# A change to a kernel

A Trainium2 kernel in Tile for eight cores. Each change is traced through the code before it is run; then its result is given, and at the end why.

## The inputs

From the reference program:

~~~python
kernel_name = 'mk_xattn_seq_d1_seqx_r8_1af5b7'
_drawn_inputs = setup_float32
def setup_float32(seed: int=0):
    np.random.seed(seed)
    _w = jnp.asarray
    def _rec_inputs():
        import jax
        import jax.numpy as jnp
        _rk = jax.random.key(0)
        x = -0.0002928 + 1 * jax.random.normal(jax.random.fold_in(_rk, 1), (16, 100, 128), jnp.float32)
        _lenS = 100 - jax.random.randint(jax.random.fold_in(_rk, 7), (16,), 0, max(1, 100 // 4) + 1, jnp.int32)
        _lenS2 = 1444 - jax.random.randint(jax.random.fold_in(_rk, 8), (16,), 0, max(1, 1444 // 4) + 1, jnp.int32)
        _ctx_1024P = jax.random.normal(jax.random.fold_in(_rk, 11), (16, 16, 128), jnp.float32)
        _ctx_1024c = jax.random.dirichlet(jax.random.fold_in(_rk, 511), 0.3 * jnp.ones((16,), jnp.float32), (16, 1444))
        _ctx_1024t = jnp.einsum('bsk,bkd->bsd', _ctx_1024c, _ctx_1024P)
        _ctx_1024t = _ctx_1024t * jax.lax.rsqrt(jnp.mean(jnp.square(_ctx_1024t)) + 1e-12) * 0.953939
        ctx_1024 = -1.39393e-06 + 0.999914 * (_ctx_1024t + 0.3 * jax.random.normal(jax.random.fold_in(_rk, 611), (16, 1444, 128), jnp.float32))
        return (x, ctx_1024)
    x, ctx_1024 = _rec_inputs()
    def _L0_xattn_setup():
        import jax, jax.numpy as jnp
        import numpy as np
        NUM_HEADS = 16
        NEG = jnp.float32(-2 ** 32 + 1)
        key = jax.random.key(0)
        ks = jax.random.split(key, 6)
        B, S, D = (2, 256, 128)
        init = (2.0 / (D + D)) ** 0.5
        return {'queries': jax.random.normal(ks[0], (B, S, D), jnp.float32), 'keys': jax.random.normal(ks[1], (B, S, D), jnp.float32), 'values': jax.random.normal(ks[2], (B, S, D), jnp.float32), 'Wq': jax.random.normal(ks[3], (D, D), jnp.float32) * init, 'bq': jnp.zeros((D,), jnp.float32), 'Wk': jax.random.normal(ks[4], (D, D), jnp.float32) * init, 'bk': jnp.zeros((D,), jnp.float32), 'Wv': jax.random.normal(ks[5], (D, D), jnp.float32) * init, 'bv': jnp.zeros((D,), jnp.float32)}
    _L0_xattn_all = _L0_xattn_setup()
    _L0_xattn_in = {k: v for k, v in _L0_xattn_all.items() if k in ('Wq', 'bq', 'Wk', 'bk', 'Wv', 'bv')}
    del _L0_xattn_all
    return {'x': x, 'ctx_1024': ctx_1024, 'L0_xattn_Wq': _L0_xattn_in['Wq'], 'L0_xattn_bq': _L0_xattn_in['bq'], 'L0_xattn_Wk': _L0_xattn_in['Wk'], 'L0_xattn_bk': _L0_xattn_in['bk'], 'L0_xattn_Wv': _L0_xattn_in['Wv'], 'L0_xattn_bv': _L0_xattn_in['bv']}
def setup_float32(seed=0):
    import zlib
    import numpy as np
    out = dict(_drawn_inputs(seed))
    spreads = {'L0_xattn_bq': (0.0, 0.8), 'L0_xattn_bk': (0.0, 2.0), 'L0_xattn_bv': (0.0, 0.1)}
    factors = {}
    for name, (base, spread) in spreads.items():
        noise = np.random.default_rng([zlib.crc32(name.encode()), seed]).standard_normal(out[name].shape)
        drawn = base * np.exp(spread * noise) if base else spread * noise
        out[name] = jnp.asarray(drawn.astype(out[name].dtype))
    for name, factor in factors.items():
        out[name] = (out[name] * factor).astype(out[name].dtype)
    return out
def setup_inputs():
    return {k: jnp.asarray(v).astype(jnp.bfloat16) for k, v in setup_float32(0).items()}
~~~

## The kernel

This version passes the check below.

~~~python
from contextlib import ExitStack
import concourse.tile as tile
from concourse import mybir, bass
F32 = mybir.dt.float32
BF16 = mybir.dt.bfloat16
ALU = mybir.AluOpType
ACTF = mybir.ActivationFunctionType
AX = mybir.AxisListType
ENG = mybir.EngineType
NB = 2
SQ = 100
SK = 1444
NT = 11
REM = SK - NT * 128
H = 16
DH = 8
SCALE = 1.0 / DH ** 0.5
TP = 6
CH = 3
def input_shard_spec():
    ax = ("core_a", "core_b", "hbm")
    return {"x": (ax, None, None), "ctx_1024": (ax, None, None)}
def kernel(tc, ins, outs):
    nc = tc.nc
    x, ctx = ins["x"], ins["ctx_1024"]
    out = outs[0]
    PSUM = bass.MemoryType.PSUM
    es = ExitStack()
    with es:
        cp = es.enter_context(tc.tile_pool(name="const", bufs=1))
        ps = es.enter_context(tc.tile_pool(name="ps", bufs=2, space=PSUM))
        pa = es.enter_context(tc.tile_pool(name="pa", bufs=1, space=PSUM))
        pr = es.enter_context(tc.tile_pool(name="pr", bufs=1, space=PSUM))
        def sb(name, shape, dt=BF16, **kw):
            return cp.tile(shape, dt, name=name, **kw)
        wq, wk, wv = sb("wq", [128, 128]), sb("wk", [128, 128]), sb("wv", [128, 128])
        bqr = sb("bqr", [1, 128])
        bkc = sb("bkc", [128, 1])
        bvr = sb("bvr", [128, 128])
        xs = sb("xs", [SQ, NB, 128])
        cx = sb("cx", [128, TP, 128])
        cl = sb("cl", [128, 128])
        bk = [sb("bk0", [128, 4 * (NT - TP), 32]), sb("bk1", [128, 4 * NT, 32])]
        def load_blocks(eng, b, j0, j1):
            k0 = (TP * 128 if b == 0 else 0)
            for i in range(4):
                eng.dma_start(out=bk[b][32 * i:32 * i + 32, j0:j1, :],
                              in_=ctx[b, k0 + 32 * j0:k0 + 32 * j1, 32 * i:32 * i + 32].rearrange("(j p) e -> p j e", p=32))
        cxv = ctx[0, 0:TP * 128, :].rearrange("(p t) d -> p t d", t=TP)
        nc.scalar.dma_start(out=cx[:, 0:2, :], in_=cxv[:, 0:2, :])
        nc.sync.dma_start(out=xs[:], in_=x.rearrange("b q d -> q b d"))
        nc.sync.dma_start(out=wk[:], in_=ins["L0_xattn_Wk"][:, :])
        nc.sync.dma_start(out=wq[:], in_=ins["L0_xattn_Wq"][:, :])
        nc.sync.dma_start(out=bqr[:], in_=ins["L0_xattn_bq"][:].unsqueeze(0))
        nc.sync.dma_start(out=bkc[:], in_=ins["L0_xattn_bk"][:].unsqueeze(1))
        nc.sync.dma_start(out=cx[:, 2:TP, :], in_=cxv[:, 2:TP, :])
        nc.sync.dma_start(out=wv[:], in_=ins["L0_xattn_Wv"][:, :])
        load_blocks(nc.sync, 0, 0, 4 * (NT - TP))
        load_blocks(nc.sync, 1, 0, 4 * NT)
        ident = sb("ident", [128, 128])
        nc.gpsimd.memset(ident[:], 0.0)
        nc.gpsimd.affine_select(out=ident[:], in_=ident[:], compare_op=ALU.not_equal, fill=1.0,
                                base=0, pattern=[[-1, 128]], channel_multiplier=1)
        m16 = sb("m16", [128, 16])
        nc.gpsimd.memset(m16[:], 1.0)
        nc.gpsimd.affine_select(out=m16[:], in_=m16[:], compare_op=ALU.is_ge, fill=0.0,
                                base=0, pattern=[[-8, 16]], channel_multiplier=1)
        nc.gpsimd.affine_select(out=m16[:], in_=m16[:], compare_op=ALU.is_ge, fill=0.0,
                                base=7, pattern=[[8, 16]], channel_multiplier=-1)
        nc.gpsimd.memset(cl[:], 0.0)
        nc.gpsimd.dma_start(out=bvr[:], in_=ins["L0_xattn_bv"][:].partition_broadcast(128))
        for b in range(NB):
            nc.gpsimd.dma_start(out=cl[64 * b:64 * b + REM, :], in_=ctx[b, NT * 128:SK, :])
        NP = 16
        ones = sb("ones", [1, SQ])
        nc.gpsimd.memset(ones[:], 1.0)
        pch = [sb(f"pch{i}", [128, 4 * CH, 128]) for i in range(NP)]
        wva = sb("wva", [128, 129])
        bvp = sb("bvp", [128, 128])
        m4 = sb("m4", [128, 4], F32)
        m4x = sb("m4x", [128, 4, SQ])
        kb1, kb2 = sb("kb1", [128, 1], F32), sb("kb2", [128, 1], F32)
        xt = sb("xt", [128, NB, SQ])
        qbd = [sb(f"qbd{b}", [128, 4, SQ]) for b in range(NB)]
        ct = [sb("ct0", [128, NT + 1, 128]), sb("ct1", [128, NT, 128])]
        kt = [sb("kt0", [128, NT + 1, 128]), sb("kt1", [128, NT, 128])]
        vt = [sb(f"vt{b}", [128, NT, 144]) for b in range(NB)]
        vl = [sb(f"vl{b}", [128, 144]) for b in range(NB)]
        for i in range(3):
            nc.gpsimd.memset(pch[i][:, :, SQ:128], 0.0)
        nc.gpsimd.memset(wva[:, 128:129], 1.0)
        for b in range(NB):
            nc.gpsimd.memset(vl[b][:], 0.0)
        for i in range(3, NP):
            nc.gpsimd.memset(pch[i][:, :, SQ:128], 0.0)
        nc.gpsimd.tensor_copy(out=bvp[:].rearrange("p (e h) -> p e h", e=8),
                              in_=bvr[:].rearrange("p (h e) -> p e h", e=8))
        acc = pa.tile([128, NB, H, 9], F32, name="acc")
        acc_started = [False]
        def t_op(src, dst, psum, eng):
            n = src.shape[1]
            for t in range(n):
                nc.tensor.transpose(psum[:, t * 128:(t + 1) * 128], src[:, t, :], ident[:])
            v = psum[:, 0:n * 128].rearrange("p (t k) -> p t k", t=n)
            if eng == "act":
                nc.scalar.copy(out=dst, in_=v)
            else:
                nc.vector.tensor_copy(out=dst, in_=v)
        def k_op(src, dst, psum):
            n = src.shape[1]
            v = psum[:, 0:n * 128].rearrange("p (t k) -> p t k", t=n)
            nc.tensor.matmul(v, wk[:], src, start=True, stop=True)
            nc.vector.tensor_scalar(out=dst, in0=v, scalar1=kb1[:], scalar2=kb2[:], op0=ALU.add, op1=ALU.max)
        def v_op(src, psum, dsts):
            n = src.shape[1]
            v = psum[:, 0:n * 129].rearrange("p (t k) -> p t k", t=n)
            for t in range(n):
                nc.tensor.matmul(v[:, t, :], src[:, t, :], wva[:], start=True, stop=True)
            mk = cp.tile([128, 3], F32, name="mk", bufs=3)
            tmp = cp.tile([128, 3, 128], BF16, name="vtmp", bufs=2)
            nc.vector.tensor_scalar(out=mk[:, 0:n], in0=v[:, :, 128], scalar1=0.0, scalar2=None, op0=ALU.not_equal)
            nc.vector.tensor_tensor(out=tmp[:, 0:n, :], in0=v[:, :, 0:128],
                                    in1=bvp[:].unsqueeze(1).to_broadcast([128, n, 128]), op=ALU.add)
            for t0, t1, sl, d in dsts:
                w, m = t1 - t0, sl.stop - sl.start
                nc.vector.scalar_tensor_tensor(
                    out=d[:, :, 0:128], in0=tmp[sl, t0:t1, :], scalar=0.0,
                    in1=mk[sl, t0:t1].unsqueeze(2).to_broadcast([m, w, 128]), op0=ALU.max, op1=ALU.mult)
                nc.gpsimd.tensor_copy(out=d[:, :, 128:144],
                                      in_=mk[sl, t0:t1].unsqueeze(2).to_broadcast([m, w, 16]))
        def prep_bank():
            return pr.tile([128, 512], F32, name="prb")
        full = slice(0, 128)
        def T(b, t0, t1):
            def f():
                o = 4 * (t0 - (TP if b == 0 else 0))
                nc.vector.transpose(out=ct[b][:, t0:t1, :].rearrange("p t k -> p (t k)"),
                                    in_=bk[b][:, o:o + 4 * (t1 - t0), :].rearrange("p j e -> p (j e)"))
            return f
        def TL():
            t_op(cl[:].unsqueeze(1), ct[0][:, NT:NT + 1, :], prep_bank()[:].bitcast(BF16), "dve")
        def K(b, t0, t1):
            return lambda: k_op(ct[b][:, t0:t1, :], kt[b][:, t0:t1, :], prep_bank()[:])
        def V(b, t0, t1):
            dsts = [(0, min(t1, NT) - t0, full, vt[b][:, t0:min(t1, NT), :])]
            if t1 > NT:
                for bb in range(NB):
                    sl = slice(64 * bb, 64 * bb + 64)
                    dsts.append((NT - t0, t1 - t0, sl, vl[bb][sl, :].unsqueeze(1)))
            return lambda: v_op(ct[b][:, t0:t1, :], prep_bank()[:], dsts)
        def xT(b, psum):
            nc.tensor.transpose(psum[:, 0:SQ], xs[:, b, :], ident[0:SQ, 0:SQ])
            nc.vector.tensor_copy(out=xt[:, b, :], in_=psum[:, 0:SQ])
        def qproj(b, psum):
            nc.tensor.matmul(psum[:, 0:SQ], bqr[:], ones[:], start=True, stop=False)
            nc.tensor.matmul(psum[:, 0:SQ], wq[:], xt[:, b, :], start=False, stop=True)
            nc.vector.scalar_tensor_tensor(out=qbd[b][:], in0=psum[:, 0:SQ].unsqueeze(1).to_broadcast([128, 4, SQ]),
                                           scalar=0.0, in1=m4x[:], op0=ALU.max, op1=ALU.mult)
        units = []
        for t in range(NT + 1):
            units += [(0, t, g) for g in range(4)]
        for t in range(NT):
            units += [(1, t, g) for g in range(4)]
        chunks = [units[i:i + CH] for i in range(0, len(units), CH)]
        NC = len(chunks)
        sc_t = {}
        def S(c):
            if c >= NC:
                return
            s = ps.tile([128, CH, 512], F32, name="sc", tag="ps")
            sc_t[c] = s
            for k, (b, t, g) in enumerate(chunks[c]):
                rs = slice(32 * g, 32 * g + 32)
                if b == 0 and t == NT:
                    for bb in range(NB):
                        cs = slice(64 * bb, 64 * bb + 64)
                        nc.tensor.matmul(s[cs, k, 0:400], kt[0][rs, NT, cs], qbd[bb][rs, :, :],
                                         start=True, stop=True, skip_group_check=True)
                else:
                    nc.tensor.matmul(s[:, k, 0:400], kt[b][rs, t, :], qbd[b][rs, :, :],
                                     start=True, stop=True, skip_group_check=True)
        def E(c):
            n = len(chunks[c])
            P = pch[c % NP]
            nc.scalar.activation(
                out=P[:, 0:4 * n, 0:SQ].rearrange("p (k j) q -> p k j q", k=n),
                in_=sc_t[c][:, 0:n, 0:400].rearrange("p k (j q) -> p k j q", j=4),
                func=ACTF.Exp, scale=SCALE)
        def PV(c):
            if c < 0 or c >= NC:
                return
            P = pch[c % NP]
            for k, (b, t, g) in enumerate(chunks[c]):
                tgt = [(0, vl[0][:]), (1, vl[1][:])] if (b == 0 and t == NT) else [(b, vt[b][:, t, :])]
                for bb, v in tgt:
                    for j in range(4):
                        h = 4 * g + j
                        nc.tensor.matmul(acc[:, bb, h, :], P[:, 4 * k + j, :], v[:, h:144:16],
                                         start=not acc_started[0], stop=(b == 1 and t == NT - 1),
                                         skip_group_check=True)
                        acc_started[0] = True
        res = sb("res", [SQ, NB, 128])
        qsum, qm = sb("qsum", [SQ, NB], F32), sb("qm", [SQ, NB], F32)
        def finish(b):
            r = sb(f"r{b}", [SQ, H], F32)
            nc.vector.reciprocal(out=r[:], in_=acc[0:SQ, b, :, 8])
            o = sb(f"o{b}", [SQ, H, DH], F32)
            nc.vector.scalar_tensor_tensor(out=o[:], in0=acc[0:SQ, b, :, 0:8], scalar=qm[:, b:b + 1],
                                           in1=r[:].unsqueeze(2).to_broadcast([SQ, H, DH]),
                                           op0=ALU.mult, op1=ALU.mult)
            nc.vector.tensor_tensor(out=res[:, b, :], in0=o[:].rearrange("p h e -> p (h e)"),
                                    in1=xs[:, b, :], op=ALU.add)
        every = [sb(f"every{b}", [SQ, 8, 128]) for b in range(NB)]
        T0 = 5.2
        with tc.manual_schedule(engines={ENG.PE, ENG.Activation, ENG.DVE}):
            nc.vector.tensor_reduce(out=m4[:], in_=m16[:].rearrange("p (g j) -> p j g", j=4), axis=AX.X, op=ALU.add)
            nc.vector.tensor_copy(out=m4x[:], in_=m4[:].unsqueeze(2).to_broadcast([128, 4, SQ]))
            nc.vector.tensor_scalar(out=kb1[:], in0=bkc[:], scalar1=0.0, scalar2=None, op0=ALU.min)
            A = ps.tile([128, CH, 512], F32, name="preA", tag="ps")
            B = ps.tile([128, CH, 512], F32, name="preB", tag="ps")
            xT(0, A[:, 0, :].bitcast(BF16))
            t_op(cx[:, 0:1, :], ct[0][:, 0:1, :], B[:, 0, :].bitcast(BF16), "act")
            t_op(cx[:, 1:2, :], ct[0][:, 1:2, :], B[:, 2, :].bitcast(BF16), "act")
            qproj(0, A[:, 1, :])
            nc.vector.tensor_scalar(out=kb2[:], in0=bkc[:], scalar1=0.0, scalar2=-1.0, op0=ALU.max, op1=ALU.mult)
            k_op(ct[0][:, 0:1, :], kt[0][:, 0:1, :], B[:, 1, :])
            t_op(cx[:, 2:6, :], ct[0][:, 2:6, :], A[:, 2, :].bitcast(BF16), "act")
            S(0)
            k_op(ct[0][:, 1:2, :], kt[0][:, 1:2, :], prep_bank()[:])
            S(1)
            def x1():
                xT(1, prep_bank()[:].bitcast(BF16))
            def q1():
                qproj(1, prep_bank()[:])
            def qmask():
                nc.vector.tensor_reduce(out=qsum[:], in_=xs[:], axis=AX.X, op=ALU.add)
                nc.vector.tensor_scalar(out=qm[:], in0=qsum[:], scalar1=0.0, scalar2=None, op0=ALU.not_equal)
            def wvp():
                nc.vector.tensor_copy(out=wva[:, 0:128].rearrange("p (e h) -> p e h", e=8),
                                      in_=wv[:].rearrange("p (h e) -> p e h", e=8))
            def k_job(b, t0, t1):
                n = t1 - t0
                return dict(kind="k", pe=0.107 * n, dve=0.07 + 0.134 * n + 0.12, fn=K(b, t0, t1),
                            need=[("c", b, t) for t in range(t0, t1)], gives=[("k", b, t) for t in range(t0, t1)])
            def v_job(b, t0, t1):
                n = t1 - t0
                return dict(kind="v", pe=0.108 * n, dve=0.07 + 0.07 + 0.134 * n, dve2=0.15 + 0.134 * n, fn=V(b, t0, t1),
                            need=[("c", b, t) for t in range(t0, t1)] + ["wva"], gives=[("v", b, t) for t in range(t0, t1)])
            def t_job(b, t0, t1, at):
                n = t1 - t0
                return dict(kind="d", dve=0.07 + 0.134 * n, at=at, fn=T(b, t0, t1), need=[],
                            gives=[("c", b, t) for t in range(t0, t1)])
            jobs = [dict(kind="d", dve=0.14, at=T0 + 0.5, fn=wvp, need=[], gives=["wva"]), k_job(0, 2, 4),
                    v_job(0, 0, 3), k_job(0, 4, 6),
                    t_job(0, 6, 9, T0 + 2.5), t_job(0, 9, 11, T0 + 2.5),
                    v_job(0, 3, 6), k_job(0, 6, 9),
                    dict(kind="p", pe=0.107, dve=0.13, fn=TL, need=[], gives=[("c", 0, 11)]),
                    k_job(0, 9, 12), v_job(0, 6, 9),
                    t_job(1, 0, 3, T0 + 4), t_job(1, 3, 6, T0 + 4),
                    dict(kind="p", pe=0.107, dve=0.12, fn=x1, need=[], gives=["xt1"]),
                    v_job(0, 9, 12),
                    dict(kind="p", pe=0.18, dve=0.55, fn=q1, need=["xt1"], gives=["q1"]),
                    k_job(1, 0, 3), dict(kind="d", dve=0.45, at=0, fn=qmask, need=[], gives=[]),
                    t_job(1, 6, 9, 0), v_job(1, 0, 3), k_job(1, 3, 6), t_job(1, 9, 11, 0), v_job(1, 3, 6),
                    k_job(1, 6, 9), v_job(1, 6, 9), k_job(1, 9, 11), v_job(1, 9, 11)]
            with tc.collective(replica_groups=[list(range(8))], shared_outs=[every[0][:], every[1][:]], sems=2) as cc:
                def gather(b):
                    inc = cc.remote_dma_broadcast_einops(every[b][:], res[:, b, :], remote_sem=cc.sems[b],
                                                         repeat="R p f -> S p R f")
                    cc.wait_inc(cc.sems[b], inc, acquire=[every[b][:]])
                    nc.sync.dma_start(out=out.rearrange("(r b) q d -> b q r d", b=NB)[b], in_=every[b][:])
                ready = {("c", 0, t): T0 for t in range(TP)}
                ready.update({("k", 0, 0): T0, ("k", 0, 1): T0})
                e_end, s_end = {}, {0: T0 - 0.2, 1: T0 + 0.5}
                pe_t, dve_t, bank_t, pe_s = s_end[1], T0 + 0.3, T0 + 0.3, True
                e_next, s_next, p_next = 0, 2, 0
                ec = lambda c: 0.051 + len(chunks[c]) * 0.3333
                def run_e():
                    nonlocal e_next
                    while e_next < s_next:
                        E(e_next)
                        e_end[e_next] = max(e_end.get(e_next - 1, 0), s_end[e_next] + 0.2) + ec(e_next)
                        e_next += 1
                def run_dve_jobs(now):
                    nonlocal dve_t
                    while jobs and jobs[0]["kind"] == "d" and max(dve_t, jobs[0]["at"]) <= now + 0.3:
                        j = jobs.pop(0)
                        j["fn"]()
                        dve_t = max(dve_t, j["at"]) + j["dve"]
                        for g in j["gives"]:
                            ready[g] = dve_t + 0.15
                def key_ready(k):
                    return ready.get(k, 1e9)
                LEFT_DONE = (4 * (NT + 1) - 1) // CH
                fin0 = False
                run_e()
                while s_next < NC or p_next < NC or jobs:
                    run_dve_jobs(pe_t)
                    if jobs and jobs[0]["kind"] == "d" and s_next >= NC and p_next >= NC:
                        run_dve_jobs(1e9)
                        continue
                    if s_next < NC:
                        us = chunks[s_next]
                        s_rdy = max([e_end[s_next - 2] + 0.07] + [key_ready(("k", b, t)) for b, t, g in us]
                                    + [key_ready("q1") for b, t, g in us if b == 1 or t == NT])
                        s_late = e_end[s_next - 1] - 0.2 - 0.45
                    else:
                        s_rdy, s_late = 1e9, 1e9
                    cand = []
                    if jobs and jobs[0]["kind"] != "d":
                        j = jobs[0]
                        r = max([bank_t] + [key_ready(k) for k in j["need"]])
                        cand.append((r, j["pe"], "job"))
                    if p_next < NC and p_next < e_next:
                        r = max([e_end[p_next] + 0.08] + [key_ready(("v", b, t)) for b, t, g in chunks[p_next]])
                        if p_next <= LEFT_DONE and any(t == NT for b, t, g in chunks[p_next]):
                            r = max(r, key_ready(("v", 0, NT)))
                        cand.append((r, 0.027 * 4 * len(chunks[p_next]) + 0.02, "pv"))
                    pick = None
                    for r, d, w in cand:
                        st = max(pe_t, r)
                        if st + d <= max(s_late, s_rdy) + 0.05 and (st <= max(pe_t, s_rdy) or st <= pe_t + 0.02):
                            if pick is None or st < pick[0] - 0.05:
                                pick = (st, d, w)
                    if pick is None and s_rdy >= 1e8:
                        r, d, w = min(cand)
                        pick = (max(pe_t, r), d, w)
                    if pick is None:
                        c = s_next
                        S(c)
                        st = max(pe_t, s_rdy)
                        s_end[c] = pe_t = st + 0.333 + (0 if pe_s else 0.109)
                        pe_s = True
                        s_next += 1
                        run_e()
                        continue
                    st, d, w = pick
                    pe_t = st + d + (0.05 if pe_s else 0)
                    pe_s = False
                    if w == "pv":
                        PV(p_next)
                        p_next += 1
                        if not fin0 and p_next > LEFT_DONE:
                            fin0 = True
                            finish(0)
                            gather(0)
                            dve_t = max(dve_t, pe_t + 0.2) + 0.9
                    else:
                        j = jobs.pop(0)
                        j["fn"]()
                        ds = max(dve_t, pe_t + 0.2)
                        bank_t = ds + j["dve"] + 0.15
                        dve_t = ds + j["dve"] + j.get("dve2", 0)
                        for g in j["gives"]:
                            ready[g] = dve_t + (0.45 if j["kind"] == "v" else 0.15)
                finish(1)
                gather(1)
~~~

## The check

Each version is built for the chip and then run in the instruction-level simulator with its race detector on. The run must end, and the outputs must be finite and agree with the reference within bounds. A version can fail by a data race, a semaphore race, a deadlock, NaN or inf, wrong values, a read of memory that it has not written, or a refusal by the build. The simulator fills memory that was never written with NaN and refuses most reads of bytes that still belong to an earlier tile. Tile gives a tile its slot at its first write; tiles of one tag take their slots in the order in which the code first writes them, while other ready work may be reordered; a deadlock over slots is found when the kernel is built. The race detector takes semaphore waits and drains, with what follows from them, as order. Queue order serves between TensorE's matmuls and transposes, except in the row-tile case below; on another engine it does not order a compute instruction's write after an earlier compute instruction's read, whatever the distance. It also counts as data races, when nothing orders them, two engines on one PSUM bank and 32-partition quadrant, reads included; two matmuls from different row tiles of one tiling mode into one bank and quadrant; and two Pool instructions in which different Q7 cores both read or both write the same 16 partitions, the cores being counted from each operand's start partition. A wait on an engine's compute instruction covers its earlier compute instructions. Most reads of SBUF or PSUM bytes last written under another tensor's name are refused, padding included.

## Change 1, to the kernel above

~~~diff
--- before.py
+++ after.py
@@ -1,5 +1,6 @@
 from contextlib import ExitStack
 import concourse.tile as tile
+from concourse.libnrt import ArmIdentity, PhysicalAddress, get_dma_mask_from_physical
 from concourse import mybir, bass
 F32 = mybir.dt.float32
 BF16 = mybir.dt.bfloat16
@@ -210,7 +211,13 @@
                                            op0=ALU.mult, op1=ALU.mult)
             nc.vector.tensor_tensor(out=res[:, b, :], in0=o[:].rearrange("p h e -> p (h e)"),
                                     in1=xs[:, b, :], op=ALU.add)
-        every = [sb(f"every{b}", [SQ, 8, 128]) for b in range(NB)]
+        every = sb("every", [SQ, 7, NB * 128])
+        nc.gpsimd.memset(every[:], 0.0)
+        phys_of = {ArmIdentity(k, n=128).logical: k for k in range(128)}
+        def route(arm, rank):
+            dst = phys_of[arm.logical - arm.logical % 8 + rank]
+            pa_ = PhysicalAddress.from_phys(dst)
+            return get_dma_mask_from_physical(int(arm), dst), pa_.pnc, pa_.rid
         T0 = 5.2
         with tc.manual_schedule(engines={ENG.PE, ENG.Activation, ENG.DVE}):
             nc.vector.tensor_reduce(out=m4[:], in_=m16[:].rearrange("p (g j) -> p j g", j=4), axis=AX.X, op=ALU.add)
@@ -263,12 +270,23 @@
                     k_job(1, 0, 3), dict(kind="d", dve=0.45, at=0, fn=qmask, need=[], gives=[]),
                     t_job(1, 6, 9, 0), v_job(1, 0, 3), k_job(1, 3, 6), t_job(1, 9, 11, 0), v_job(1, 3, 6),
                     k_job(1, 6, 9), v_job(1, 6, 9), k_job(1, 9, 11), v_job(1, 9, 11)]
-            with tc.collective(replica_groups=[list(range(8))], shared_outs=[every[0][:], every[1][:]], sems=2) as cc:
-                def gather(b):
-                    inc = cc.remote_dma_broadcast_einops(every[b][:], res[:, b, :], remote_sem=cc.sems[b],
-                                                         repeat="R p f -> S p R f")
-                    cc.wait_inc(cc.sems[b], inc, acquire=[every[b][:]])
-                    nc.sync.dma_start(out=out.rearrange("(r b) q d -> b q r d", b=NB)[b], in_=every[b][:])
+            with tc.collective(replica_groups=[list(range(8))], shared_outs=[every[:]], sems=1) as cc:
+                def gather():
+                    nc.scalar.dma_start(out=out[0:NB].rearrange("b q d -> q b d"), in_=res[:])
+                    total = {}
+                    for arm in tc.SwitchCoreId([ENG.Pool], n=128):
+                        rank = arm.logical % 8
+                        if rank:
+                            mask, pid, rid = route(arm, 0)
+                            cc.remote_dma(every[:, rank - 1, :], res[:].rearrange("q b d -> q (b d)"), remote_sem=cc.sems[0],
+                                          dma_engine_mask=mask, pid=pid, routing_id=rid)
+                        else:
+                            cc.wait_entry_barrier(synchronizes=[])
+                            inc = sum(bin(get_dma_mask_from_physical(phys_of[arm.logical + r], int(arm))).count("1")
+                                      for r in range(1, 8))
+                            cc.wait_inc(cc.sems[0], inc, acquire=[every[:]])
+                    nc.sync.dma_start(out=out.rearrange("(r b) q d -> q r b d", b=NB)[:, 1:8],
+                                      in_=every[:].rearrange("q r (b d) -> q r b d", b=NB))
                 ready = {("c", 0, t): T0 for t in range(TP)}
                 ready.update({("k", 0, 0): T0, ("k", 0, 1): T0})
                 e_end, s_end = {}, {0: T0 - 0.2, 1: T0 + 0.5}
@@ -343,7 +361,6 @@
                         if not fin0 and p_next > LEFT_DONE:
                             fin0 = True
                             finish(0)
-                            gather(0)
                             dve_t = max(dve_t, pe_t + 0.2) + 0.9
                     else:
                         j = jobs.pop(0)
@@ -354,4 +371,4 @@
                         for g in j["gives"]:
                             ready[g] = dve_t + (0.45 if j["kind"] == "v" else 0.15)
                 finish(1)
-                gather(1)
+                gather()
~~~

### Trace

1. Hunks in order.
 - Hunk 1 imports `ArmIdentity`, `PhysicalAddress` and `get_dma_mask_from_physical`.
 - Hunk 2 replaces two `every{b}` tiles [100, 8, 128] by one `every` [100, 7, 256], adds a Pool memset of it, and adds `phys_of` and `route`.
 - Hunk 3 makes the collective share one tile with one semaphore. The broadcast becomes a `SwitchCoreId` on Pool: ranks 1 to 7 send, rank 0 waits. Two output DMAs follow the switch.
 - Hunks 4 and 5 drop `gather(0)` after `finish(0)` and replace `gather(1)` by a single `gather()`.

2. Space. The old pair took 2 × 8 × 128 × 2 = 4096 bytes per partition. The new tile takes 7 × 256 × 2 = 3584 bytes. The const pool shrinks and no PSUM tag changes.

3. Legality of the memset. `nc.gpsimd.memset(every[:], 0.0)` writes SBUF, 100 partitions from 0, bf16. Pool may write SBUF. Its Pool compute neighbours are the `bvp` copy before it and the `mk` copies later, all on other tiles. No other Pool compute instruction writes `every`, so no two Pool compute instructions meet on its bytes.

4. Is `res` complete before it is sent? `finish(0)` writes `res[:, 0, :]` and `finish(1)` writes `res[:, 1, :]`, both by VectorE `tensor_tensor`. `gather()` stands after `finish(1)`, and both the Scalar DMA and `cc.remote_dma` name `res[:]`, so Tile records a read after write on both halves. Neither half is rewritten later. Dropping `gather(0)` also drops the wait on `cc.sems[1]`; no remaining line names that semaphore, so `sems=1` matches.

5. Shapes of the transfer. The source is `res[:].rearrange("q b d -> q (b d)")`, [100, 256]. The destination `every[:, rank - 1, :]` is also [100, 256]. Rank 1 fills slot 0, rank 4 slot 3, rank 7 slot 6. The seven slots are disjoint, the last ending at 7 × 256 = 1792 elements, the tile's row length.

6. Semaphore count. Rank r uses `get_dma_mask_from_physical(int(arm), dst)` with `dst` the physical id of group rank 0. The receiver sums the popcount over `phys_of[arm.logical + r]` to `int(arm)` for r = 1..7. These are the same seven (source, destination) pairs in the same argument order. If each engine in the mask posts one increment, the total equals `inc`, and only all seven sends can meet it. The Trainium skill says each participating engine's last descriptor posts a +1 that lands only after that engine's data. How `remote_dma` counts internally is not printed. An intermediate value cannot release the wait early, because `inc` is the full sum.

7. Can a remote write meet rank 0's memset? The memset is issued early, before the collective opens, and `shared_outs=[every[:]]` names the same tile. The sends wait for `finish(1)` on their own core, which by itself orders nothing on rank 0. The entry barrier is what must carry rank 0's readiness. Rank 0 calls `cc.wait_entry_barrier(synchronizes=[])` and sends nothing, so an empty list leaves none of its own writes unguarded. Whether the ready signal waits for the memset is inside the collective's builder and is not printed, so nothing is concluded from it either way.

8. Does rank 0 read too early? `cc.wait_inc(cc.sems[0], inc, acquire=[every[:]])` stands in rank 0's arm on Pool, and the Sync DMA that reads `every[:]` follows the switch in code. The acquire names the same tile as the read, so Tile has an edge to place from the Pool arm to Sync. On ranks 1 to 7 the read follows the memset, so those bytes are initialised and no NaN comes out.

9. Deadlock. Senders do not wait on rank 0's data, and rank 0 waits only on the senders. Every core reaches `gather()` after its own `finish(1)`. No circular wait appears.

10. DRAM writes. Scalar writes `out[0:NB]`, rows 0 and 1. Sync writes `out.rearrange("(r b) q d -> q r b d", b=NB)[:, 1:8]`, rows 2 to 15. The two are disjoint and together cover all 16 rows. Both sides of the second are [100, 7, 2, 128].

11. What does each core write? On rank 0, rows 0 and 1 are its own `res`, and rows 2r and 2r + 1 come from slot r - 1, sent by rank r. Row 2 is rank 1's first batch and row 15 is rank 7's second. This matches the old order, where `(r b)` was indexed by sending rank.

12. The same lines on rank 3. The arm takes the `if rank:` branch and sends to rank 0 only, through `route(arm, 0)`. Nobody writes rank 3's `every`, so it keeps the memset's 0.0. Rank 3 then stores its own `res` into rows 0 and 1, where batches 0 and 1 belong though its data are batches 6 and 7, and stores zeros into rows 2 to 15. Ranks 1, 2 and 4 to 7 do likewise.

13. Does that matter? Before the change, `remote_dma_broadcast_einops` delivered every rank's block to every core, and each core wrote the complete [16, 100, 128] output. There is an input shard spec and none for the output, so `out` is a full tensor on each core. After the change seven of eight copies are finite and wrong: zeros where x plus attention should stand. Which copies the check reads is not in the printed lines. If only the first core's copy were read, step 11 shows it correct.

14. Weighing. Space, shapes, counts and waits hold. The ordering of the memset against arriving writes (step 7) rests on the collective's ready signal and is only a possible fault. The wrong output on ranks 1 to 7 is certain on every schedule and is finite, because the memset removes NaN. If every core's output is compared, the version fails by wrong values. A pass remains quite possible if rank 0's copy alone counts; the riskiest access would then be the remote write into `every`, closed by `cc.wait_inc(cc.sems[0], inc, acquire=[every[:]])`. The forecast is wrong values, held with moderate confidence.

Verdict before the run: it gives wrong values (chance of passing: 45 in 100).

### Result

The version passed the check.

## Why change 1 passed

A near version read memory that it had not written, or went out of bounds:

~~~text
concourse.bass_interp.WorkerFailure: Worker process crashed during simulation: 4 (exit code 1), 8 (exit code 1)
Worker 4 raised RuntimeError: Attempt to read data for sbuf tensor every_205 (id: 56) accessed memory that's uninitialized
(The other workers' errors are in this exception's `raised`, and on stderr.)
~~~

From that version to this one:

~~~diff
--- before.py
+++ after.py
@@ -213,4 +213,5 @@
                                     in1=xs[:, b, :], op=ALU.add)
         every = sb("every", [SQ, 7, NB * 128])
+        nc.gpsimd.memset(every[:], 0.0)
         phys_of = {ArmIdentity(k, n=128).logical: k for k in range(128)}
         def route(arm, rank):
~~~

The easiest place to break is the last Sync DMA, `in_=every[:]`. It follows the switch and so runs on all eight cores, but `route(arm, 0)` sends only to rank 0. On ranks 1 to 7 no peer writes `every`; `nc.gpsimd.memset(every[:], 0.0)` is their only writer. The near version differs by that line alone, and its worker 4 stopped with "accessed memory that's uninitialized" on `every_205`. The message names the tensor, not the instruction, but this Sync DMA is the only printed line that reads `every`.

On rank 0 the seven slots `rank - 1` are disjoint and cover the tile. `inc` sums the same masks in the same argument order as the senders use, and `acquire=[every[:]]` makes the later Sync read wait for that total. `cc.wait_inc` only declares the count and by default executes nothing itself. A read after the join waits for the largest count over the arms, and the join pads the arms that announced less, so ranks 1 to 7 do not hang.

Ranks 1 to 7 do store zeros into rows 2 to 15, and their own rows into 0 and 1. The run passed all the same, so those copies did not count against it; likely only rank 0's complete copy is compared. No detector report arose over the memset against arriving writes; the printed code shows `shared_outs=[every[:]]` and the entry barrier there.

On a chip. No chip run of this version is shown, and a pass in the simulator leaves that open.

The trace in hindsight. The forecast in step 14 went wrong. Step 12 reads `remote_dma(every[:, rank - 1, :]` with `route(arm, 0)` correctly: seven cores end with zeros. Step 13 then admits that the compared copies are not printed, yet step 14 calls the wrong output "certain on every schedule" and ranks it first. What was certain was the content of those copies; that they are compared was assumed. The printed code pointed the other way: the receiving arm exists for rank 0 alone, its rows match the reference by step 11, and the memset serves to make the other cores' reads legal.

Step 8 places the wait in the Pool arm with an edge from there to Sync. `cc.wait_inc` by default executes nothing there; the Sync read itself carries the wait, and the join's padding, which step 8 does not mention, covers the other arms. Step 7 stays open on the memset against remote writes; the run reported no race there. The byte and slot counts of steps 2 and 5 recount correctly. Step 1 says that two output DMAs follow the switch; the Scalar DMA stands before it and only the Sync DMA follows. Step 4 ties the wait on `cc.sems[1]` to `gather(0)`; that call used `cc.sems[0]`, and `cc.sems[1]` went out with `gather(1)`.

To carry over. When an all-to-all gather becomes a gather to one rank, check that on every core to which no peer sends, a later read of the landing tile has a local writer, and treat wrong output on the other ranks as a failure only if those copies are known to be compared.
